# A change to a kernel

A Trainium2 kernel in raw Bass. Each change is traced through the code before it is run; then its result is given, and at the end why.

## The inputs

The reference program's inputs, by name, type and shape:

~~~text
x: float32 [4, 512, 256]
ctx_2048: float32 [4, 1601, 512]
mask_BxS2_if0: int32 [4, 1601]
L0_xattn_W_in: float32 [256, 256]
L0_xattn_b_in: float32 [256]
L0_xattn_g_res: float32 [256]
L0_xattn_g_init: float32 [512]
L0_ffn_gate_w: float32 [256, 8]
L0_ffn_w1: float32 [8, 256, 1024]
L0_ffn_w3: float32 [8, 256, 1024]
L0_ffn_w2: float32 [8, 1024, 256]
~~~

## The kernel

This version passes the check below. Parts that the changes do not touch are left out, as marked.

~~~python
import math
from contextlib import ExitStack
import numpy as np
import concourse.bass as bass
from concourse import mybir
P = 128
B, S, D = 4, 512, 256
S2, CD = 1601, 512
E, F = 8, 1024
T = B * S
TPB = S // P
PAIRS = TPB // 2
KD, KF = D // P, F // P
HALF = F // 2
EPS_LN, EPS_RMS, EPS_LOGP = 1e-5, 1e-5, 1e-3
BLOCKS = (2 * T + E * (P - 1) + E - 1) // P
assert BLOCKS == 39
STEP_PAIRS = BLOCKS // 2
TABLE = 1 + 2 * STEP_PAIRS + 3
PREV_BIT = 3
F_CHUNK, F_W2, F_W3, F_LOAD, F_RUN = (1 << n for n in range(6, 11))
CHUNK_BIT = 11
OUT_INIT = 32
CH = -(-S2 // P)
FULL = S2 // CH
RAW_SEM = 48
def build(nc, x, ctx, lens, w_in, b_in, g_res, g_init, gate_w, w1, w3, w2, out):
    f32, f32r, bf16 = mybir.dt.float32, mybir.dt.float32r, mybir.dt.bfloat16
    i32, u8, u32 = mybir.dt.int32, mybir.dt.uint8, mybir.dt.uint32
    ALU, ACT, AX = mybir.AluOpType, mybir.ActivationFunctionType, mybir.AxisListType
    ds = bass.ds
    logp = np.float32(-EPS_LOGP)
    dt = np.float32(-np.log(-np.expm1(logp)))
    a, c = float(np.exp(-dt)), float(np.exp(logp))
    decay = [c * a ** k for k in range(P) if c * a ** k >= float(np.finfo(np.float32).tiny)]
    stack = ExitStack()
    with stack:
        def sb(name, shape, dtype, on=stack):
            return on.enter_context(nc.sbuf_tensor(name, shape, dtype))
        def sem(name):
            return stack.enter_context(nc.semaphore(name))
        z_dram = nc.dram_tensor("z_rows", (T + P, D), f32, kind="Internal").ap()
        depool_dram = [nc.dram_tensor(f"depool_rows{b}", (S, D), f32, kind="Internal").ap() for b in range(B)]
# ... lines 44 to 58 left out
        UP = 2 * KD * F
        RAW = UP + KF * D
# ... lines 61 to 64 left out
        with ExitStack() as early:
            batch = sb("batch", [P, 4, TPB, D], f32, early)
            hn, hnT, zT = batch[:, 0], [batch[:, 1], batch[:, 2]], batch[:, 3]
            N_LIST = 2 * B * TPB
# ... lines 69 to 75 left out
        dep, hp = (t[:, :].rearrange("p (j d) -> p j d", d=D) for t in (gact, hmul))
        with ExitStack() as early:
            sb("first_slot", [P, 2, RAW], f32, early)
            x_all = sb("x_all", [P, B * TPB, D], f32, early)
            ctx_sb = sb("ctx_sb", [P, 2, TPB, CD], f32, early)
            z = sb("z", [P, 2, TPB, D], f32, early)
            onehot_lo = sb("onehot_lo", [P, 2, CH, P], bf16, early)
            lo_hot = ctx_sb[:, :, :, :].rearrange("p q j d -> p (q j d)")[:, 0:N_LIST * P // 2].bitcast(bf16)\
                .rearrange("p (n c) -> p n c", c=P)
            early_rows = onehot_lo[:, :, :, :].rearrange("p q k t -> p (q k t)")
            hi_eq = early_rows[:, 0:N_LIST * TABLE].rearrange("p (n c) -> p n c", c=TABLE)
            startm = early_rows[:, N_LIST * TABLE:N_LIST * (TABLE + 2 * E)].bitcast(f32)\
                .rearrange("p (n e) -> p n e", e=E)
        split = sb("split", [P, 2, 2, RAW], f32r)
        up_hi, up_lo = (split[:, :, n, 0:UP].rearrange("p s (m k f) -> p s m k f", m=2, k=KD) for n in range(2))
        split_chunk = split[:, :, :, :].rearrange("p s n (m c) -> p (s n m) c", m=3)
        dn_hi, dn_lo = (split[:, :, n, UP:RAW].rearrange("p s (k d) -> p s k d", k=KF) for n in range(2))
        iota_m8 = sb("iota_m8", [P, TPB], f32)
        sumsq = sb("sumsq", [P, 2, TPB], f32)
        st1 = sb("st1", [P, TPB, 6], f32)
        mv1 = sb("mv1", [P, TPB, 2], f32)
        vin = sb("vin", [P, 2 * TPB], f32)
        rs = sb("rs", [P, 2, 2 * TPB], f32)
        nb1 = sb("nb1", [P, TPB], f32)
        st2 = sb("st2", [P, TPB, 6], f32)
        mv2 = sb("mv2", [P, TPB, 2], f32)
        vin2 = sb("vin2", [P, TPB], f32)
        rs2 = sb("rs2", [P, TPB], f32)
        nb2 = sb("nb2", [P, TPB], f32)
        logits = sb("logits", [P, TPB, E], f32)
        top = sb("top", [P, TPB, 8], f32)
        topi = sb("topi", [P, TPB, 8], u32)
        topf = sb("topf", [P, 2, TPB], f32)
        oh = sb("oh", [P, 2, B * TPB, E], f32)
        picked = sb("picked", [P, TPB, E], bf16)
        gap = sb("gap", [P, TPB], f32)
        egap = sb("egap", [P, TPB], f32)
        den = sb("den", [P, TPB], f32)
        wts = sb("wts", [P, 2, B * TPB], f32)
        base = sb("base", [P, E], f32)
        posf = sb("posf", [P, TPB, E], f32)
        posm = sb("posm", [P, 2, TPB, E], f32)
        rank = sb("rank", [P, 2, B * TPB], i32)
        rank_lo = sb("rank_lo", [P, 2, B * TPB], i32)
        rank_hi = sb("rank_hi", [P, 2, B * TPB], i32)
        rank_lof = sb("rank_lof", [P, 2, B * TPB], f32)
        blk = sb("blk", [P, 2, B * TPB], f32)
        number = sb("number", [P, TABLE], f32)
        unused = sb("unused", [P, TABLE], f32)
        tiles_b = sb("tiles_b", [P, 2 * B * TPB], bf16)
        w_parts = sb("w_parts", [P, 3, 2 * B * TPB], bf16)
        w_rest = sb("w_rest", [P, 2, 2 * B * TPB], f32)
        idx_all = sb("idx_all", [P, TABLE], i32)
        w_all = sb("w_all", [P, TABLE], f32)
        NBC = B * CH
        with ExitStack() as early:
            ln_i = sb("ln_i", [P, B, CH], i32, early)
            ln_f = sb("ln_f", [P, 4, B, CH], f32, early)
            keep = sb("keep", [P, 4 * NBC], f32, early)
            ln_s = sb("ln_s", [P, 4, B, CH], f32, early)
            ln_c = sb("ln_c", [P, 4, NBC], i32, early)
            ln_t = sb("ln_t", [P, NBC], i32, early)
            ln_b = sb("ln_b", [P, 4, NBC], i32, early)
            ln_v = sb("ln_v", [P, 8, NBC], f32, early)
            ln_p = sb("ln_p", [P, 3, NBC], i32, early)
        dg = sb("dg", [P, 2, TPB, D], f32)
        onehot_hi = sb("onehot_hi", [P, NBC, TPB], bf16)
        bmask = sb("bmask", [P, B, TPB], bf16)
        plugf = sb("plugf", [P, B, TPB], f32)
        plugi = sb("plugi", [P, B * TPB], i32)
        n_i = sb("n_i", [P, E], i32)
        nblk = sb("nblk", [P, E], f32)
        cum = sb("cum", [P, E], f32)
        start = sb("start", [P, E], f32)
        stepm = sb("stepm", [P, 4, E], f32)
        steps = sb("steps", [P, 4], f32)
        low = sb("low", [P, 4], f32)
        fields = sb("fields", [P, 8], f32)
        weights = sb("weights", [P, 8], f32)
        word = sb("word", [P, 1], f32)
        table = sb("table", [1, TABLE], i32)
        blocks_i = sb("blocks_i", [1, 1], i32)
        gidx = sb("gidx", [P, 2], i32)
        wtok = sb("wtok", [P, 2], f32)
        itok = sb("itok", [P, 2], i32)
        xblk = sb("xblk", [P, 2, D], f32)
        xT_hi = sb("xT_hi", [P, 2, KD, P], f32r)
        xT_lo = sb("xT_lo", [P, 2, KD, P], f32r)
        yblk = sb("yblk", [P, 2, D], f32)
        iota_i = yblk[:, 0, 0:P].bitcast(i32)
        ids_i = yblk[:, 1, 0:T // P + 1].bitcast(i32)
        bank = [stack.enter_context(nc.psum_tensor(f"bank{n}", [P, HALF], f32)) for n in range(8)]
        pT, pH, pD = bank[0:2], bank[2:4], bank[4:6]
        p_logit = bank[6][:, 0:TPB * E]
        p_rank = bank[6][:, 64:64 + TPB * E]
        p_total = bank[6][:, 128:128 + E]
        p_prefix = bank[7][:, 0:4 * B]
        p_count = bank[7][:, 64:64 + B * TPB]
        p_plug = bank[7][:, 128:128 + B * TPB]
        p_idx = bank[7][:, 256:256 + 2 * TABLE]
        p_w = bank[5][:, 0:3 * TABLE]
        p_word = bank[4][0:1, 0:TABLE]
        p_win = bank[2]
        p_gate, p_lin = [bank[0], bank[2]], [bank[1], bank[3]]
        p_hT = bank[4:6]
        p_xT = bank[6][:, 0:D]
        p_y = bank[7][:, 0:D]
        names = """lens_in small_in consts keep_ready bytes_ready iota_ready wT_ready scan_ready prefix_ready
            carry_step onehot_ready count_ready bmask_ready plugmm_ready plug_ready gw_ready pad_ready
            ids_ready base_step affine_step sq_ready st1_ready mv1_ready vin_ready rs_ready nb1_ready
            hn_ready tn_ready hnT_ready hp_ready depmm_ready dep_ready hmm_ready xd_ready x1_ready
            st2_ready mv2_ready vin2_ready rs2_ready nb2_ready z_ready tz_ready zT_ready logit_mm
            logit_ready top_ready topi_ready topf_ready gap_ready egap_ready den_ready
            wts_ready oh_ready picked_ready rank_mm posf_ready posm_ready rank_ready
            lohot_ready hi_step tile_step part_step list_mm idx_step fields_ready word_ready word_mm
            blocks_ready bf16_ready idx_ready z_rows tbl_step table_ready
            raw_first raw_ready hi_ready lo_first lo_ready x1_rows added_rows
            up0_done up1_done silu0_done silu1_done h0_done h1_done th0_done th1_done
            hT0hi_ready hT0lo_ready hT1hi_ready hT1lo_ready xT_done xThi_ready xTlo_ready
            gidx_ready meta_ready y_done y_ready settled_pool settled_sp""".split()
        s = {n: sem(n) for n in names}
        x_in = [sem(f"x_in{b}") for b in range(B)]
        ctx_in = [sem(f"ctx_in{b}") for b in range(B)]
        dep_rows = [sem(f"dep_rows{b}") for b in range(B)]
        dg_in = [sem(f"dg_in{b}") for b in range(B)]
        z_out = [sem(f"z_out{b}") for b in range(B)]
        blk_in = [sem(f"blk_in{q}") for q in range(2)]
        block = stack.enter_context(nc.Block())
        def pair(t, n):
            return t[:, 2 * n:2 * n + 2, :].rearrange("p j d -> p (j d)")
        def raw_load(eng, e, slot, signal, parts=(0, 1, 2)):
            for m in parts:
                to = raw_dn[:, ds(slot, 1)] if m == 2 else raw_up[:, ds(slot, 1), m]
                eng.dma_start(to, (w1, w3, w2)[m][ds(e, 1)].rearrange("o (k p) n -> p (o k) n", p=P))\
                   .then_inc(signal, 16)
        def step_word(eng, i):
            entry, top = table[0:1, ds(i, 1)], (3 << CHUNK_BIT) - 1
            if eng is nc.tensor:
                return eng.value_load(entry).with_bounds(min_val=0, max_val=top)
            return eng.value_load(entry, min_val=0, max_val=top)
        def expert(word):
            return word & (E - 1)
        def chunk_of(word):
            return (word >> CHUNK_BIT).with_bounds(min_val=0, max_val=2)
        def expert_before(word):
            return (word >> PREV_BIT) & (E - 1)
        def settle(eng):
            eng.sem_inc(s[f"settled_{'pool' if eng is nc.gpsimd else 'sp'}"], 1)
        def over_steps(eng, body):
            body(0, 0, 0, step_word(eng, 0))
            with eng.Fori(0, STEP_PAIRS) as pair:
                word = step_word(eng, pair * 2 + 1)
                with eng.If(word & F_RUN):
                    body(pair * 2 + 1, 1, pair, word)
                    word = step_word(eng, pair * 2 + 2)
                    with eng.If(word & F_RUN):
                        body(pair * 2 + 2, 0, pair + 1, word)
        def block_count(eng):
            eng.wait_ge(s["blocks_ready"], 1)
            return eng.value_load(blocks_i[:, :], min_val=E, max_val=BLOCKS)
        def at_end(eng, blocks, drain):
            with eng.If(blocks & 1):
                drain(blocks - 1, 0)
            with eng.If((blocks + 1) & 1):
                drain(blocks - 1, 1)
        def split_hi(act, raw3, m):
            act.activation(split_chunk[:, ds(raw3 * 2 + m, 1)], raw_chunk[:, ds(raw3 + m, 1)], ACT.Copy)\
               .then_inc(s["hi_ready"], 1)
        def split_lo(dve, e, raw3, m, signal="lo_ready"):
            dve.wait_ge(s["hi_ready"], e * 3 + m + 1)
            dve.tensor_tensor(split_chunk[:, ds(raw3 * 2 + m + 3, 1)], raw_chunk[:, ds(raw3 + m, 1)],
                              split_chunk[:, ds(raw3 * 2 + m, 1)].bitcast(f32), ALU.subtract)\
               .then_inc(s[signal], 1)
        @block.sync
        def _(sp):
            sp.wait_ge(s["keep_ready"], 1)
            sp.dma_start(ln_i[0:FULL, :, :], lens[:, 0:FULL * CH].rearrange("b (p c) -> p b c", c=CH))\
              .then_inc(s["lens_in"], 16)
            sp.dma_start(ln_i[FULL:FULL + 1, :, 0:S2 - FULL * CH],
                         lens[:, FULL * CH:S2].unsqueeze(0)).then_inc(s["lens_in"], 16)
            def load_ctx(b):
                sp.dma_start(ctx_sb[:, b % 2], ctx[b, 0:S, :].rearrange("(j p) d -> p j d", p=P))\
                  .then_inc(ctx_in[b], 16)
            def load_x(b):
                sp.dma_start(x_all[:, b * TPB:(b + 1) * TPB, :], x[b].rearrange("(j p) d -> p j d", p=P))\
                  .then_inc(x_in[b], 16)
            load_x(0)
# ... lines 263 to 265 left out
            sp.dma_start(win[:, :, :], w_in.rearrange("(k p) n -> p k n", p=P)).then_inc(s["small_in"], 16)
            with nc.allow_non_contiguous_dma(reason="256 elements"):
                sp.dma_start(gres[:, :], g_res.rearrange("(k p) -> p k", p=P)).then_inc(s["small_in"], 16)
            sp.dma_start(gate[:, :, :], gate_w.rearrange("(k p) n -> p k n", p=P)).then_inc(s["small_in"], 16)
# ... lines 270 to 276 left out
            for k in range(B + 2):
                if k >= 2:
                    b = k - 2
                    sp.wait_ge(s["x1_ready"], PAIRS * (b + 1))
                    sp.dma_start(out[b * S:(b + 1) * S, :].rearrange("(j p) d -> p j d", p=P),
                                 x_all[:, b * TPB:(b + 1) * TPB, :]).then_inc(s["x1_rows"], 16)
                if k + 2 < B:
                    sp.wait_ge(s["hp_ready"], TPB * (k + 1))
                    sp.wait_ge(s["sq_ready"], TPB * (k + 1))
                    load_ctx(k + 2)
                if k < B:
                    sp.wait_ge(s["dep_ready"], PAIRS * (k + 1))
                    sp.dma_start(depool_dram[k].rearrange("(j p) d -> p j d", p=P), dep)\
                      .then_inc(dep_rows[k], 16)
                if k >= 2:
                    sp.wait_ge(s["z_ready"], TPB * (b + 1))
                    sp.dma_start(z_dram[b * S:(b + 1) * S, :].rearrange("(j p) d -> p j d", p=P), z[:, b % 2])\
                      .then_inc(z_out[b], 16)
                for e, m in parts[max(k - 1, 0):k] if k < B + 1 else parts[k - 1:]:
                    raw_load(sp, e, e, s["raw_ready"] if e else s["raw_first"], (m,))
            sp.wait_ge(s["lo_first"], 3)
            sp.wait_ge(s["raw_ready"], RAW_SEM)
            sp.wait_ge(s["xT_done"], 1)
            raw_load(sp, 2, 0, s["raw_ready"])
            sp.wait_ge(s["table_ready"], 1)
            def step(i, q, half, word):
                with sp.If(word & F_LOAD):
                    e = expert(word).with_bounds(min_val=0, max_val=E - 4)
                    sp.wait_ge(s["lo_ready"], e * 3 + 6)
                    settle(sp)
                    sp.wait_ge(s["raw_ready"], RAW_SEM * (e + 2))
                    settle(sp)
                    raw_load(sp, e + 3, (e + 1) & 1, s["raw_ready"])
            over_steps(sp, step)
        @block.gpsimd
        def _(pool):
            pool.memset(ident[:, :], 0.0).then_inc(s["affine_step"], 1)
            pool.memset(tri[:, :], 1.0).then_inc(s["affine_step"], 1)
            pool.memset(decayT[:, :], 0.0).then_inc(s["affine_step"], 1)
            pool.iota(iota_i, pattern=[[1, P]], base=0, channel_multiplier=0).then_inc(s["affine_step"], 1)
            pool.iota(ids_i, pattern=[[P, T // P + 1]], base=1, channel_multiplier=1)\
                .then_inc(s["affine_step"], 1)
            pool.memset(neg_half[:, :], -0.5).then_inc(s["affine_step"], 1)
            pool.wait_ge(s["affine_step"], 6)
            pool.affine_select(out=ident[:, :], in_=ident[:, :], compare_op=ALU.not_equal, fill=1.0,
                               base=0, pattern=[[-1, P]], channel_multiplier=1).then_inc(s["consts"], 1)
            pool.affine_select(out=tri[:, :], in_=tri[:, :], compare_op=ALU.is_gt, fill=0.0,
                               base=0, pattern=[[1, P]], channel_multiplier=-1).then_inc(s["consts"], 1)
            for k, v in enumerate(decay):
                if k:
                    pool.wait_ge(s["affine_step"], 6 + k)
                pool.affine_select(out=decayT[:, :], in_=decayT[:, :], compare_op=ALU.not_equal, fill=v,
                                   base=-k, pattern=[[1, 2 * P]], channel_multiplier=-1)\
                    .then_inc(s["affine_step"], 1)
            def pad_out():
                pool.wait_ge(s["pad_ready"], 1)
                for n in range(2):
                    pool.dma_start(out[T + n * P // 2:T + (n + 1) * P // 2, :], zeros[0:P // 2, :])\
                        .then_inc(s["added_rows"], OUT_INIT // 2)
            def pow1(b):
                pool.wait_ge(s["vin_ready"], 2 * (b + 1))
                pool.tensor_tensor(rs[:, b % 2], vin[:, :], neg_half[:, :], ALU.pow).then_inc(s["rs_ready"], 1)
            def gather(b):
                pool.wait_ge(s["plug_ready"], 1)
                pool.wait_ge(dep_rows[b], 16)
                if b >= 2:
                    pool.wait_ge(s["xd_ready"], b - 1)
                for j in range(TPB):
                    n = b * TPB + j
                    pool.indirect_dma_start(dg[:, b % 2, j, :], None, depool_dram[b][:, :],
                                            bass.IndirectOffsetOnAxis(ap=plugi[:, n:n + 1], axis=0))\
                        .then_inc(dg_in[b], 16)
            def pow2(b):
                pool.wait_ge(s["vin2_ready"], b + 1)
                pool.tensor_tensor(rs2[:, :], vin2[:, :], neg_half[:, 0:TPB], ALU.pow)\
                    .then_inc(s["rs2_ready"], 1)
            for k in range(B + 2):
                if k < B:
                    pow1(k)
                if k == 0:
                    pad_out()
                if 1 <= k <= B:
                    gather(k - 1)
                if k >= 2:
                    pow2(k - 2)
            pool.wait_ge(s["hi_step"], 1)
            pool.wait_ge(s["bf16_ready"], 14)
            half = slice(0, B * TPB)
            pool.tensor_tensor(hi_idx[:, half, 1, :], hi_eq[:, half, :],
                               tiles_b[:, half].unsqueeze(2).broadcast_to([P, B * TPB, TABLE]), ALU.mult)\
                .then_inc(s["tile_step"], 1)
            def block_rows(i, q):
                pool.wait_ge(s["gidx_ready"], i + 1)
                settle(pool)
                pool.indirect_dma_start(xblk[:, q, :], None, z_dram[:, :],
                                        bass.IndirectOffsetOnAxis(ap=gidx[:, q:q + 1], axis=0))\
                    .then_inc(blk_in[q], 16)
            def add_rows(i, q):
                pool.wait_ge(s["y_ready"], i + 2)
                pool.wait_ge(s["added_rows"], OUT_INIT + 16 * i)
                settle(pool)
                pool.indirect_dma_start(out[:, :], bass.IndirectOffsetOnAxis(ap=itok[:, q:q + 1], axis=0),
                                        yblk[:, q, :], None, compute_op=ALU.add).then_inc(s["added_rows"], 16)
            pool.wait_ge(s["z_rows"], 16)
            for b in range(B):
                pool.wait_ge(z_out[b], 16)
            pool.wait_ge(s["sq_ready"], B * TPB)
            block_rows(0, 0)
            block_rows(1, 1)
            blocks = block_count(pool)
            pool.wait_ge(s["table_ready"], 1)
            pool.wait_ge(s["xT_done"], 1)
            block_rows(2, 0)
            pool.wait_ge(s["x1_rows"], 16 * B)
            def step(i, q):
                pool.wait_ge(s["xT_done"], i + 2)
                block_rows(i + 3, 1 - q)
                if not isinstance(i, int):
                    add_rows(i - 1, 1 - q)
            step(0, 0)
            with pool.Fori(0, STEP_PAIRS) as pair:
                with pool.If(step_word(pool, pair * 2 + 1) & F_RUN):
                    step(pair * 2 + 1, 1)
                    with pool.If(step_word(pool, pair * 2 + 2) & F_RUN):
                        step(pair * 2 + 2, 0)
            at_end(pool, blocks, add_rows)
# ... lines 403 to 408 left out
        def _(act):
            def squares(b):
                act.wait_ge(ctx_in[b], 16)
                for j in range(TPB):
                    n = b * TPB + j
                    if n >= 2:
                        act.wait_ge(s["sq_ready"], n - 1)
                    act.activation(xblk[:, n % 2, :].bitcast(bf16), ctx_sb[:, b % 2, j, :], ACT.Square,
                                   accum_out=sumsq[:, b % 2, j:j + 1]).then_inc(s["sq_ready"], 1)
            def norm_first(b):
                act.wait_ge(s["nb1_ready"], b + 1)
                for j in range(TPB):
                    if b >= 1:
                        act.wait_ge(s["tn_ready"], TPB * b)
                    act.activation(hn[:, j, :], x_all[:, b * TPB + j, :], ACT.Identity,
                                   scale=rs[:, b % 2, TPB + j:TPB + j + 1], bias=nb1[:, j:j + 1])\
                       .then_inc(s["hn_ready"], 1)
            def transposed_first(b):
                if b >= 2:
                    act.wait_ge(s["hmm_ready"], TPB * (b - 1))
                for n in range(PAIRS):
                    act.wait_ge(s["tn_ready"], b * TPB + 2 * n + 2)
                    act.activation(pair(hnT[b % 2], n), pT[n][:, :], ACT.Copy)\
                       .then_inc(s["hnT_ready"], 1)
            def norm_second(b):
                act.wait_ge(s["nb2_ready"], b + 1)
                if b >= 2:
                    act.wait_ge(z_out[b - 2], 16)
                    act.wait_ge(s["tz_ready"], TPB * (b - 1))
                for j in range(TPB):
                    act.activation(z[:, b % 2, j, :], x_all[:, b * TPB + j, :], ACT.Identity,
                                   scale=rs2[:, j:j + 1], bias=nb2[:, j:j + 1]).then_inc(s["z_ready"], 1)
            def transposed_second(b):
                if b >= 1:
                    act.wait_ge(s["logit_mm"], b)
                for n in range(PAIRS):
                    act.wait_ge(s["tz_ready"], b * TPB + 2 * n + 2)
                    act.activation(pair(zT, n), pT[n][:, :], ACT.Copy)\
                       .then_inc(s["zT_ready"], 1)
            def exp_gap(b):
                act.wait_ge(s["gap_ready"], b + 1)
                act.activation(egap[:, :], gap[:, :], ACT.Exp).then_inc(s["egap_ready"], 1)
# ... lines 451 to 477 left out
            def xT(i, q):
                act.wait_ge(s["xT_done"], i + 1)
                act.activation(xT_hi[:, q], p_xT, ACT.Copy).then_inc(s["xThi_ready"], 1)
            def hT(i, q, half):
                act.wait_ge(s[f"th{half}_done"], i + 1)
                act.activation(hT_hi[:, q, half * KF // 2:(half + 1) * KF // 2], p_hT[half][:, :], ACT.Copy)\
                   .then_inc(s[f"hT{half}hi_ready"], 1)
            def silu(i, half):
                act.wait_ge(s[f"up{half}_done"], i + 1)
                act.activation(gact[:, half * HALF:(half + 1) * HALF], p_gate[half][:, :], ACT.Silu)\
                   .then_inc(s[f"silu{half}_done"], 1)
            def y(i, q):
                act.wait_ge(s["y_done"], i + 1)
                act.wait_ge(s["added_rows"], OUT_INIT + 16 * (i - 1))
                act.wait_ge(s["meta_ready"], i + 1)
                act.activation(yblk[:, q, :], p_y, ACT.Copy, scale=wtok[:, q:q + 1]).then_inc(s["y_ready"], 1)
            def step(i, q, half, word):
# ... lines 495 to 500 left out
                hT(i, q, 0)
                with act.If(word & F_CHUNK):
                    e = expert(word)
                    act.wait_ge(s["raw_ready"], RAW_SEM * (e + 1))
                    raw3 = ((e + 1) & 1) * 3
                    split_hi(act, raw3, chunk_of(word))
                    with act.If(word & F_W2):
                        with act.If(word & F_W3):
                            split_hi(act, raw3, 1)
                        if later:
# ... lines 511 to 514 left out
            def drain(i, q):
                hT(i, q, 1)
                y(i, q)
# ... lines 518 to 523 left out
        def _(dve):
            dve.memset(ln_i[:, :, :], 0).then_inc(s["keep_ready"], 1)
            dve.memset(keep[:, :], 1.0).then_inc(s["keep_ready"], 1)
            dve.wait_ge(s["keep_ready"], 2)
            dve.memset(keep[:, :].rearrange("p (n c) -> p n c", c=CH)[:, :, 0:1], 0.0).then_inc(s["keep_ready"], 1)
            dve.memset(zeros[:, :], 0.0).then_inc(s["pad_ready"], 1)
            dve.memset(base[:, :], 0.0).then_inc(s["base_step"], 1)
# ... lines 531 to 543 left out
            for r in range(2):
                dve.tensor_copy(tiles_b[:, r * B * TPB:(r + 1) * B * TPB], iota_f[:, 0:B * TPB])\
                   .then_inc(s["bf16_ready"], 1)
            low, high, lowok, lowneg, ok0, ok1, ok, hif = (ln_v[:, n_, :] for n_ in range(8))
            def lengths():
                dve.wait_ge(s["lens_in"], 32)
                dve.wait_ge(s["keep_ready"], 3)
                dve.tensor_copy(ln_f[:, :, :, :], ln_i[:, :, :].bitcast(u8).rearrange("p b (c k) -> p k b c", k=4))\
                   .then_inc(s["bytes_ready"], 1)
                dve.wait_ge(s["bytes_ready"], 1)
                dve.tensor_tensor_scan(ln_s[:, :, :, :].rearrange("p k b c -> p (k b c)"), keep[:, :],
                                       ln_f[:, :, :, :].rearrange("p k b c -> p (k b c)"), 0.0, ALU.mult, ALU.add)\
                   .then_inc(s["scan_ready"], 1)
                dve.wait_ge(s["prefix_ready"], 1)
                dve.tensor_tensor(ln_c[:, :, :].rearrange("p k (b c) -> p (k b) c", c=CH),
                                  ln_s[:, :, :, :].rearrange("p k b c -> p (k b) c"),
                                  p_prefix.unsqueeze(2).broadcast_to([P, 4 * B, CH]), ALU.add)\
                   .then_inc(s["carry_step"], 1)
                n = 1
                for k in range(4):
                    dve.wait_ge(s["carry_step"], n)
                    dve.tensor_scalar(ln_b[:, k, :], ln_c[:, k, :], 255, None, ALU.bitwise_and)\
                       .then_inc(s["carry_step"], 1)
                    n += 1
                    if k < 3:
                        dve.tensor_scalar(ln_t[:, :], ln_c[:, k, :], 8, None, ALU.logical_shift_right)\
                           .then_inc(s["carry_step"], 1)
                        dve.wait_ge(s["carry_step"], n + 1)
                        dve.tensor_tensor(ln_c[:, k + 1, :], ln_c[:, k + 1, :], ln_t[:, :], ALU.add)\
                           .then_inc(s["carry_step"], 1)
                        n += 2
                idx, lo_i, hi_i = (ln_p[:, n_, :] for n_ in range(3))
                dve.wait_ge(s["carry_step"], n)
                dve.scalar_tensor_tensor(low, ln_b[:, 1, :], 256.0, ln_b[:, 0, :], ALU.mult, ALU.add)\
                   .then_inc(s["carry_step"], 1)
                dve.scalar_tensor_tensor(high, ln_b[:, 3, :], 256.0, ln_b[:, 2, :], ALU.mult, ALU.add)\
                   .then_inc(s["carry_step"], 1)
                dve.wait_ge(s["carry_step"], n + 2)
# ... lines 582 to 597 left out
                dve.wait_ge(s["iota_ready"], 3)
                dve.tensor_tensor(onehot_hi[:, :, :], iota_m8[:, :].unsqueeze(1).broadcast_to([P, NBC, TPB]),
                                  hif.unsqueeze(2).broadcast_to([P, NBC, TPB]), ALU.is_equal)\
                   .then_inc(s["onehot_ready"], 1)
            def position(b):
                if b >= 2:
                    dve.wait_ge(s["count_ready"], b - 1)
                for k in range(CH):
                    n = b * CH + k
                    ins = dve.tensor_scalar(onehot_lo[:, b % 2, k, :], iota_b[:, :], low[:, n:n + 1], None,
                                            ALU.is_equal)
                ins.then_inc(s["onehot_ready"], 1)
            def plugs():
                dve.wait_ge(s["count_ready"], B)
                dve.tensor_scalar(bmask[:, :, :].rearrange("p b j -> p (b j)"), p_count, 0.5, None, ALU.is_gt)\
                   .then_inc(s["bmask_ready"], 1)
            def plugs_end():
                dve.wait_ge(s["plugmm_ready"], 1)
                dve.tensor_scalar(plugf[:, :, :].rearrange("p b j -> p (b j)"), p_plug, -1.0, 0.0, ALU.add, ALU.max)\
                   .then_inc(s["bmask_ready"], 1)
                dve.wait_ge(s["bmask_ready"], 2)
                dve.tensor_scalar(plugi[:, :], plugf[:, :, :].rearrange("p b j -> p (b j)"), float(S2 - 1), None,
                                  ALU.min).then_inc(s["plug_ready"], 1)
            def stats_first(b):
                dve.wait_ge(x_in[b], 16)
                for j in range(TPB):
                    dve.bn_stats(st1[:, j, :], x_all[:, b * TPB + j, :]).then_inc(s["st1_ready"], 1)
                dve.wait_ge(s["st1_ready"], TPB * (b + 1))
                for j in range(TPB):
                    dve.bn_aggr(mv1[:, j, :], st1[:, j, :]).then_inc(s["mv1_ready"], 1)
                dve.wait_ge(s["sq_ready"], TPB * (b + 1))
                if b >= 1:
                    dve.wait_ge(s["rs_ready"], b)
                dve.tensor_scalar(vin[:, 0:TPB], sumsq[:, b % 2, :], 1.0 / CD, EPS_RMS, ALU.mult, ALU.add)\
                   .then_inc(s["vin_ready"], 1)
                dve.wait_ge(s["mv1_ready"], TPB * (b + 1))
                dve.tensor_scalar(vin[:, TPB:2 * TPB], mv1[:, :, 1], 1.0 + EPS_RMS, EPS_LN * EPS_RMS,
                                  ALU.mult, ALU.add).then_inc(s["vin_ready"], 1)
            def norm_first(b):
                dve.wait_ge(s["rs_ready"], b + 1)
                if b >= 1:
                    dve.wait_ge(s["hn_ready"], TPB * b)
                dve.scalar_tensor_tensor(nb1[:, :], mv1[:, :, 0], -1.0, rs[:, b % 2, TPB:2 * TPB],
                                         ALU.mult, ALU.mult).then_inc(s["nb1_ready"], 1)
                dve.wait_ge(ctx_in[b], 16)
                if b == 0:
                    dve.wait_ge(s["small_in"], 16 * 5)
                if b >= 1:
                    dve.wait_ge(s["depmm_ready"], TPB * b)
                for j in range(TPB):
                    dve.scalar_tensor_tensor(hp[:, j, :], ctx_sb[:, b % 2, j, 0:D], rs[:, b % 2, j:j + 1],
                                             ginit[:, :], ALU.mult, ALU.mult).then_inc(s["hp_ready"], 1)
            def depooled(b):
                if b >= 1:
                    dve.wait_ge(dep_rows[b - 1], 16)
                for n in range(PAIRS):
                    dve.wait_ge(s["depmm_ready"], b * TPB + 2 * n + 2)
                    dve.tensor_tensor(dep[:, 2 * n:2 * n + 2, :], pD[n][:, :].rearrange("p (j d) -> p j d", d=D),
                                      bin_[:, :].unsqueeze(1).broadcast_to([P, 2, D]), ALU.add)\
                       .then_inc(s["dep_ready"], 1)
            def second(b):
                dve.wait_ge(dg_in[b], 16 * TPB)
                dve.wait_ge(s["hn_ready"], TPB * (b + 1))
                flat = x_all[:, b * TPB:(b + 1) * TPB, :].rearrange("p j d -> p (j d)")
                dve.tensor_tensor(flat, flat, dg[:, b % 2].rearrange("p j d -> p (j d)"), ALU.add)\
                   .then_inc(s["xd_ready"], 1)
                dve.wait_ge(s["xd_ready"], b + 1)
                xb = x_all[:, b * TPB:(b + 1) * TPB, :]
                for n in range(PAIRS):
                    dve.wait_ge(s["hmm_ready"], b * TPB + 2 * n + 2)
                    dve.tensor_tensor(pair(xb, n), pair(xb, n), pH[n][:, :], ALU.add).then_inc(s["x1_ready"], 1)
                for j in range(TPB):
                    dve.wait_ge(s["x1_ready"], b * PAIRS + j // 2 + 1)
                    dve.bn_stats(st2[:, j, :], x_all[:, b * TPB + j, :]).then_inc(s["st2_ready"], 1)
                dve.wait_ge(s["st2_ready"], TPB * (b + 1))
                for j in range(TPB):
                    dve.bn_aggr(mv2[:, j, :], st2[:, j, :]).then_inc(s["mv2_ready"], 1)
                dve.wait_ge(s["mv2_ready"], TPB * (b + 1))
                if b >= 1:
                    dve.wait_ge(s["z_ready"], TPB * b)
                dve.tensor_scalar(vin2[:, :], mv2[:, :, 1], EPS_LN, None, ALU.add).then_inc(s["vin2_ready"], 1)
            def norm_second(b):
                dve.wait_ge(s["rs2_ready"], b + 1)
                dve.scalar_tensor_tensor(nb2[:, :], mv2[:, :, 0], -1.0, rs2[:, :], ALU.mult, ALU.mult)\
                   .then_inc(s["nb2_ready"], 1)
            def route(b):
                dve.wait_ge(s["logit_mm"], b + 1)
                dve.tensor_copy(logits[:, :, :].rearrange("p j e -> p (j e)"), p_logit).then_inc(s["logit_ready"], 1)
                dve.wait_ge(s["logit_ready"], b + 1)
                for j in range(TPB):
                    dve.max(top[:, j, :], logits[:, j, :]).then_inc(s["top_ready"], 1)
                dve.wait_ge(s["top_ready"], TPB * (b + 1))
                for j in range(TPB):
                    dve.max_index(topi[:, j, :], top[:, j, :], logits[:, j, :]).then_inc(s["topi_ready"], 1)
                dve.tensor_tensor(gap[:, :], top[:, :, 1], top[:, :, 0], ALU.subtract).then_inc(s["gap_ready"], 1)
                dve.wait_ge(s["topi_ready"], TPB * (b + 1))
                if b >= 1:
                    dve.wait_ge(s["oh_ready"], b)
                dve.tensor_copy(topf[:, :, :], topi[:, :, 0:2].rearrange("p j r -> p r j")).then_inc(s["topf_ready"], 1)
                dve.wait_ge(s["topf_ready"], b + 1)
                tiles = slice(b * TPB, (b + 1) * TPB)
                dve.tensor_tensor(oh[:, :, tiles, :], iota_f[:, 0:E].unsqueeze(1).unsqueeze(1)
                                  .broadcast_to([P, 2, TPB, E]),
                                  topf[:, :, :].unsqueeze(3).broadcast_to([P, 2, TPB, E]),
                                  ALU.is_equal).then_inc(s["oh_ready"], 1)
                dve.wait_ge(s["oh_ready"], b + 1)
                dve.tensor_tensor(picked[:, :, :], oh[:, 0, tiles], oh[:, 1, tiles], ALU.add)\
                   .then_inc(s["picked_ready"], 1)
            def places(b):
                tiles = slice(b * TPB, (b + 1) * TPB)
                dve.wait_ge(s["egap_ready"], b + 1)
                dve.tensor_scalar(den[:, :], egap[:, :], 1.0, None, ALU.add).then_inc(s["den_ready"], 1)
                dve.wait_ge(s["den_ready"], b + 1)
                dve.reciprocal(wts[:, 0, tiles], den[:, :]).then_inc(s["wts_ready"], 1)
                dve.wait_ge(s["wts_ready"], 2 * b + 1)
                dve.tensor_tensor(wts[:, 1, tiles], egap[:, :], wts[:, 0, tiles], ALU.mult)\
                   .then_inc(s["wts_ready"], 1)
                dve.wait_ge(s["rank_mm"], b + 1)
                dve.wait_ge(s["base_step"], 1 + b)
# ... lines 717 to 737 left out
            def place_rows(b):
                tiles = slice(b * TPB, (b + 1) * TPB)
                dve.wait_ge(s["rank_ready"], 5 * (b + 1))
                for r in range(2):
                    for j in range(b * TPB, (b + 1) * TPB):
                        ins = dve.tensor_scalar(lo_hot[:, r * B * TPB + j, :], iota_b[:, :], rank_lof[:, r, j:j + 1],
                                                None, ALU.is_equal)
                    ins.then_inc(s["lohot_ready"], 1)
            def scale_win():
                dve.wait_ge(s["small_in"], 16 * 5)
                dve.wait_ge(s["wT_ready"], 1)
                for k in range(KD):
                    dve.tensor_scalar(win[:, k, :], p_win[:, k * D:(k + 1) * D], gres[:, k:k + 1], None, ALU.mult)\
                       .then_inc(s["gw_ready"], 1)
# ... lines 752 to 766 left out
            for k in range(2, B + 3):
# ... lines 768 to 788 left out
                if k == B:
                    dve.wait_ge(s["hp_ready"], B * TPB)
                    dve.wait_ge(s["sq_ready"], B * TPB)
            places(B - 1)
            count = [0]
            def tbl(ins):
                count[0] += 1
                ins.then_inc(s["tbl_step"], 1)
                dve.wait_ge(s["tbl_step"], count[0])
# ... lines 798 to 885 left out
            def weight_rows(r):
                dve.wait_ge(s["part_step"], 5)
                for n in range(3):
                    dve.tensor_tensor(hi_w[:, halves[r], n, :], hi_eq[:, halves[r], :],
                                      w_parts[:, n, halves[r]].unsqueeze(2).broadcast_to(full3), ALU.mult)\
                       .then_inc(s["hi_step"], 1)
            def weights_out():
                dve.wait_ge(s["list_mm"], 2)
                dve.tensor_copy(w_all[:, :], p_w[:, 2 * TABLE:3 * TABLE]).then_inc(s["idx_ready"], 1)
                for n in (1, 0):
                    dve.wait_ge(s["idx_ready"], 3 - n)
                    dve.tensor_tensor(w_all[:, :], w_all[:, :], p_w[:, n * TABLE:(n + 1) * TABLE], ALU.add)\
                       .then_inc(s["idx_ready"], 1)
            def xT(i, q):
                dve.wait_ge(s["xThi_ready"], i + 1)
                dve.tensor_tensor(xT_lo[:, q].rearrange("p k t -> p (k t)"), p_xT,
                                  xT_hi[:, q].bitcast(f32).rearrange("p k t -> p (k t)"), ALU.subtract)\
                   .then_inc(s["xTlo_ready"], 1)
            def h(i, part):
                cols = slice(part * HALF, (part + 1) * HALF)
                dve.wait_ge(s[f"silu{part}_done"], i + 1)
                if not isinstance(i, int) or i > 0:
                    dve.wait_ge(s[f"th{part}_done"], i)
                dve.tensor_tensor(hmul[:, cols], gact[:, cols], p_lin[part][:, :], ALU.mult)\
                   .then_inc(s[f"h{part}_done"], 1)
            def hT(i, q, part):
                ks = slice(part * KF // 2, (part + 1) * KF // 2)
                dve.wait_ge(s[f"hT{part}hi_ready"], i + 1)
                dve.tensor_tensor(hT_lo[:, q, ks].rearrange("p k t -> p (k t)"), p_hT[part][:, :],
                                  hT_hi[:, q, ks].bitcast(f32).rearrange("p k t -> p (k t)"), ALU.subtract)\
                   .then_inc(s[f"hT{part}lo_ready"], 1)
            def next_index(i, q, half):
                dve.wait_ge(blk_in[q], 16 * half)
                dve.tensor_copy(gidx[:, q:q + 1], idx_all[:, ds(i, 1)]).then_inc(s["gidx_ready"], 1)
            def meta(i, q):
                dve.wait_ge(s["idx_ready"], 4)
                dve.wait_ge(s["added_rows"], OUT_INIT + 16 * (i - 1))
                dve.tensor_copy(wtok[:, q:q + 1], w_all[:, ds(i, 1)])
                dve.tensor_copy(itok[:, q:q + 1], idx_all[:, ds(i, 1)]).then_inc(s["meta_ready"], 1)
            def first_up(part):
                cols = slice(part * HALF, (part + 1) * HALF)
                dve.wait_ge(s["hi_ready"], 2)
                dve.tensor_tensor(up_lo[:, 0, :, :, cols], raw_up[:, 0, :, :, cols],
                                  up_hi[:, 0, :, :, cols].bitcast(f32), ALU.subtract)\
                   .then_inc(s["lo_first"], 1)
            def step(i, q, half, word):
# ... lines 932 to 945 left out
                if not later:
                    split_lo(dve, 0, 0, 2, "lo_first")
                    dve.wait_ge(s["lo_first"], 3)
                    dve.sem_inc(s["lo_ready"], 1)
                with dve.If(word & F_CHUNK):
                    e = expert(word)
                    raw3 = ((e + 1) & 1) * 3
                    split_lo(dve, e + 1, raw3, chunk_of(word))
                    with dve.If(word & F_W2):
                        with dve.If(word & F_W3):
                            split_lo(dve, e + 1, raw3, 1)
                        split_lo(dve, e + 1, raw3, 2)
# ... lines 958 to 967 left out
            def drain(i, q):
                hT(i, q, 1)
                meta(i, q)
# ... lines 971 to 974 left out
        def _(pe):
            def prefix():
                pe.wait_ge(s["consts"], 2)
                pe.wait_ge(s["scan_ready"], 1)
                pe.matmul(p_prefix, tri[:, :], ln_s[:, :, :, CH - 1].rearrange("p k b -> p (k b)"),
                          start=True, stop=True).then_inc(s["prefix_ready"], 1)
            def boundaries(b):
                pe.wait_ge(s["onehot_ready"], b + 2)
                for k in range(CH):
                    mm = pe.matmul(p_count[:, b * TPB:(b + 1) * TPB], onehot_lo[:, b % 2, k, :],
                                   onehot_hi[:, b * CH + k, :], start=(k == 0), stop=(k == CH - 1))
                mm.then_inc(s["count_ready"], 1)
            def plugs():
                pe.wait_ge(s["bmask_ready"], 1)
                pe.wait_ge(s["bf16_ready"], 12)
                flat = bmask[:, :, :].rearrange("p b j -> p (b j)")
                pe.matmul(p_plug, tri_b[:, :], flat, start=True, stop=False)
                pe.matmul(p_plug, ident_b[:, :], flat, start=False, stop=False)
                for j in range(TPB - 1):
                    more = TPB - 1 - j
                    mm = pe.matmul(p_plug.rearrange("p (b j) -> p b j", j=TPB)[:, :, j + 1:TPB], ones_b[:, :],
                                   bmask[:, :, j:j + 1].broadcast_to([P, B, more]),
                                   start=False, stop=(j == TPB - 2))
                mm.then_inc(s["plugmm_ready"], 1)
            def transposes(src, j, signal):
                for k in range(KD):
                    mm = pe.transpose(pT[j // 2][:, (j % 2) * D + k * P:(j % 2) * D + (k + 1) * P],
                                      src[:, j, k * P:(k + 1) * P], ident[:, :])
                mm.then_inc(signal, 1)
            def first(b):
                if b == 0:
                    pe.wait_ge(s["affine_step"], 6 + len(decay))
                if b >= 1:
                    pe.wait_ge(s["dep_ready"], PAIRS * b)
                for j in range(TPB):
                    pe.wait_ge(s["hp_ready"], b * TPB + j + 1)
                    acc = pD[j // 2][:, (j % 2) * D:(j % 2 + 1) * D]
                    mm = pe.matmul(acc, decayT[:, 0:P], hp[:, j, :], start=True, stop=(j == 0))
                    if j:
                        mm = pe.matmul(acc, decayT[:, P:2 * P], hp[:, j - 1, :], start=False, stop=True)
                    mm.then_inc(s["depmm_ready"], 1)
                if 1 <= b <= 2:
                    pe.wait_ge(s["hnT_ready"], PAIRS * b)
                elif b > 2:
                    pe.wait_ge(s["zT_ready"], PAIRS * (b - 2))
                for j in range(TPB):
                    pe.wait_ge(s["hn_ready"], b * TPB + j + 1)
                    transposes(hn, j, s["tn_ready"])
            def through_win(b):
                if b == 0:
                    pe.wait_ge(s["gw_ready"], KD)
                else:
                    pe.wait_ge(s["x1_ready"], PAIRS * b)
                for j in range(TPB):
                    pe.wait_ge(s["hnT_ready"], b * PAIRS + j // 2 + 1)
                    for k in range(KD):
                        mm = pe.matmul(pH[j // 2][:, (j % 2) * D:(j % 2 + 1) * D],
                                       hnT[b % 2][:, j, k * P:(k + 1) * P], win[:, k, :],
                                       start=(k == 0), stop=(k == KD - 1))
                    mm.then_inc(s["hmm_ready"], 1)
            def router(b):
                pe.wait_ge(s["hnT_ready"], PAIRS * min(b + 3, B))
                if b >= 1:
                    pe.wait_ge(s["zT_ready"], PAIRS * b)
                for j in range(TPB):
                    pe.wait_ge(s["z_ready"], b * TPB + j + 1)
                    transposes(z[:, b % 2], j, s["tz_ready"])
            def logits_of(b):
                if b >= 1:
                    pe.wait_ge(s["base_step"], 1 + b)
                for j in range(TPB):
                    pe.wait_ge(s["zT_ready"], b * PAIRS + j // 2 + 1)
                    for k in range(KD):
                        mm = pe.matmul(p_logit[:, j * E:(j + 1) * E], zT[:, j, k * P:(k + 1) * P], gate[:, k, :],
                                       start=(k == 0), stop=(k == KD - 1))
                mm.then_inc(s["logit_mm"], 1)
            def ranks(b):
                pe.wait_ge(s["picked_ready"], b + 1)
                pe.matmul(p_rank, tri_b[:, :], picked[:, :, :].rearrange("p j e -> p (j e)"), start=True, stop=False)
                for j in range(TPB - 1):
                    more = TPB - 1 - j
                    pe.matmul(p_rank.rearrange("p (j e) -> p j e", e=E)[:, j + 1:TPB, :], ones_b[:, :],
                              picked[:, j:j + 1, :].broadcast_to([P, more, E]), start=False, stop=(j == TPB - 2))
                for j in range(TPB):
                    mm = pe.matmul(p_total, ones_b[:, :], picked[:, j, :], start=(j == 0), stop=(j == TPB - 1))
                mm.then_inc(s["rank_mm"], 1)
            def lists(acc, rows, steps):
                for r in range(2):
                    pe.wait_ge(s["hi_step"], steps[r])
                    for n in range(r * B * TPB, (r + 1) * B * TPB):
                        mm = pe.matmul(acc, lo_hot[:, n, :], rows[:, n].rearrange("p v c -> p (v c)"),
                                       start=(n == 0), stop=(n == N_LIST - 1))
                mm.then_inc(s["list_mm"], 1)
# ... lines 1068 to 1101 left out
            def three(acc, x_hi, x_lo, w_hi, w_lo, start, stop):
                for n, (xp, wp) in enumerate(((x_hi, w_hi), (x_hi, w_lo), (x_lo, w_hi))):
                    for out_, w_ in zip(acc, wp):
                        mm = pe.matmul(out_, xp, w_, start=start and n == 0, stop=stop and n == 2)
                return mm
            def xT(i, q, half):
                pe.wait_ge(blk_in[q], 16 * (half + 1))
                for k in range(KD):
                    mm = pe.transpose(p_xT[:, k * P:(k + 1) * P], xblk[:, q, k * P:(k + 1) * P], ident[:, :])
                mm.then_inc(s["xT_done"], 1)
            def up(slot, q, part):
                def weights(t, k):
                    return [t[:, ds(slot, 1), m, k, part * HALF:(part + 1) * HALF].rearrange("p o f -> p (o f)")
                            for m in range(2)]
                for k in range(KD):
                    mm = three((p_gate[part][:, :], p_lin[part][:, :]), xT_hi[:, q, k, :], xT_lo[:, q, k, :],
                               weights(up_hi, k), weights(up_lo, k), k == 0, k == KD - 1)
                mm.then_inc(s[f"up{part}_done"], 1)
            def hT(i, part):
                pe.wait_ge(s[f"h{part}_done"], i + 1)
                for k in range(KF // 2):
                    f0 = (part * KF // 2 + k) * P
                    mm = pe.transpose(p_hT[part][:, k * P:(k + 1) * P], hmul[:, f0:f0 + P], ident[:, :])
                mm.then_inc(s[f"th{part}_done"], 1)
# ... lines 1126 to 1158 left out
            def drain(i, q):
                hT(i, 1)
                down(i, q, E - 1, (E - 1) & 1, by_halves=True)
# ... lines 1162 to 1166 left out
_INS = ["x", "ctx_2048", "mask_BxS2_if0", "L0_xattn_W_in", "L0_xattn_b_in", "L0_xattn_g_res", "L0_xattn_g_init",
        "L0_ffn_gate_w", "L0_ffn_w1", "L0_ffn_w3", "L0_ffn_w2"]
def kernel(**inputs):
    import numpy as _np
    import concourse.bacc as _bacc
    from concourse import mybir as _mybir
    from concourse.bass_utils import run_bass_kernel_spmd as _run
    nc = _bacc.Bacc("TRN2", target_bir_lowering=False, num_devices=1)
    arrays, args = {}, []
    for name in _INS:
        a = _np.ascontiguousarray(inputs[name])
        arrays[f"in_{name}"] = a
        args.append(nc.dram_tensor(f"in_{name}", a.shape, _mybir.dt.from_np(a.dtype), kind="ExternalInput").ap())
    args.append(nc.dram_tensor("out_0", (T + P, D), _mybir.dt.float32, kind="ExternalOutput").ap())
# ... lines 1181 to 1184 left out
~~~

## The check

Each version is built for the chip and then run in the instruction-level simulator with its race detector on. The run must end, and the outputs must be finite and agree with the reference within bounds. A version can fail by a data race, a semaphore race, a deadlock, NaN or inf, wrong values, a read of memory that it has not written, or a refusal by the build. The simulator fills memory that was never written with NaN and refuses most reads of bytes that still belong to an earlier tile. The race detector takes semaphore waits and drains, with what follows from them, as order. Queue order serves between TensorE's matmuls and transposes, except in the row-tile case below; on another engine it does not order a compute instruction's write after an earlier compute instruction's read, whatever the distance. It also counts as data races, when nothing orders them, two engines on one PSUM bank and 32-partition quadrant, reads included; two matmuls from different row tiles of one tiling mode into one bank and quadrant; and two Pool instructions in which different Q7 cores both read or both write the same 16 partitions, the cores being counted from each operand's start partition. A wait on an engine's compute instruction covers its earlier compute instructions. Most reads of SBUF or PSUM bytes last written under another tensor's name are refused, padding included.

## Change 1, to the kernel above

~~~diff
--- before.py
+++ after.py
@@ -128,17 +128,15 @@
         idx_all = sb("idx_all", [P, TABLE], i32)
         w_all = sb("w_all", [P, TABLE], f32)
         NBC = B * CH
-        with ExitStack() as early:
-            ln_i = sb("ln_i", [P, B, CH], i32, early)
-            ln_f = sb("ln_f", [P, 4, B, CH], f32, early)
-            keep = sb("keep", [P, 4 * NBC], f32, early)
-            ln_s = sb("ln_s", [P, 4, B, CH], f32, early)
-            ln_c = sb("ln_c", [P, 4, NBC], i32, early)
-            ln_t = sb("ln_t", [P, NBC], i32, early)
-            ln_b = sb("ln_b", [P, 4, NBC], i32, early)
-            ln_v = sb("ln_v", [P, 8, NBC], f32, early)
-            ln_p = sb("ln_p", [P, 3, NBC], i32, early)
-        dg = sb("dg", [P, 2, TPB, D], f32)
+        ln_i = sb("ln_i", [P, B, CH], i32)
+        ln_f = sb("ln_f", [P, 4, B, CH], f32)
+        keep = sb("keep", [P, 4 * NBC], f32)
+        ln_s = sb("ln_s", [P, 4, B, CH], f32)
+        ln_c = sb("ln_c", [P, 4, NBC], i32)
+        ln_t = sb("ln_t", [P, NBC], i32)
+        ln_b = sb("ln_b", [P, 4, NBC], i32)
+        ln_v = sb("ln_v", [P, 8, NBC], f32)
+        ln_p = sb("ln_p", [P, 3, NBC], i32)
         onehot_hi = sb("onehot_hi", [P, NBC, TPB], bf16)
         bmask = sb("bmask", [P, B, TPB], bf16)
         plugf = sb("plugf", [P, B, TPB], f32)
@@ -183,7 +181,7 @@
         names = """lens_in small_in consts keep_ready bytes_ready iota_ready wT_ready scan_ready prefix_ready
             carry_step onehot_ready count_ready bmask_ready plugmm_ready plug_ready gw_ready pad_ready
             ids_ready base_step affine_step sq_ready st1_ready mv1_ready vin_ready rs_ready nb1_ready
-            hn_ready tn_ready hnT_ready hp_ready depmm_ready dep_ready hmm_ready xd_ready x1_ready
+            hn_ready tn_ready hnT_ready hp_ready depmm_ready dep_ready hmm_ready x1_ready
             st2_ready mv2_ready vin2_ready rs2_ready nb2_ready z_ready tz_ready zT_ready logit_mm
             logit_ready top_ready topi_ready topf_ready gap_ready egap_ready den_ready
             wts_ready oh_ready picked_ready rank_mm posf_ready posm_ready rank_ready
@@ -339,13 +337,13 @@
             def gather(b):
                 pool.wait_ge(s["plug_ready"], 1)
                 pool.wait_ge(dep_rows[b], 16)
-                if b >= 2:
-                    pool.wait_ge(s["xd_ready"], b - 1)
+                pool.wait_ge(s["mv1_ready"], TPB * (b + 1))
+                pool.wait_ge(s["hn_ready"], TPB * (b + 1))
                 for j in range(TPB):
                     n = b * TPB + j
-                    pool.indirect_dma_start(dg[:, b % 2, j, :], None, depool_dram[b][:, :],
-                                            bass.IndirectOffsetOnAxis(ap=plugi[:, n:n + 1], axis=0))\
-                        .then_inc(dg_in[b], 16)
+                    pool.indirect_dma_start(x_all[:, n, :], None, depool_dram[b][:, :],
+                                            bass.IndirectOffsetOnAxis(ap=plugi[:, n:n + 1], axis=0),
+                                            compute_op=ALU.add).then_inc(dg_in[b], 16)
             def pow2(b):
                 pool.wait_ge(s["vin2_ready"], b + 1)
                 pool.tensor_tensor(rs2[:, :], vin2[:, :], neg_half[:, 0:TPB], ALU.pow)\
@@ -657,11 +655,6 @@
                        .then_inc(s["dep_ready"], 1)
             def second(b):
                 dve.wait_ge(dg_in[b], 16 * TPB)
-                dve.wait_ge(s["hn_ready"], TPB * (b + 1))
-                flat = x_all[:, b * TPB:(b + 1) * TPB, :].rearrange("p j d -> p (j d)")
-                dve.tensor_tensor(flat, flat, dg[:, b % 2].rearrange("p j d -> p (j d)"), ALU.add)\
-                   .then_inc(s["xd_ready"], 1)
-                dve.wait_ge(s["xd_ready"], b + 1)
                 xb = x_all[:, b * TPB:(b + 1) * TPB, :]
                 for n in range(PAIRS):
                     dve.wait_ge(s["hmm_ready"], b * TPB + 2 * n + 2)
~~~

### Trace

1. Hunks in order.
 - Hunk 1: the nine `ln_*`/`keep` tensors move from the `early` stack to the outer stack, and `dg` is gone.
 - Hunk 2: the semaphore name `xd_ready` is removed.
 - Hunk 3: `gather(b)` loses its `xd_ready` wait and gains waits on `mv1_ready` and `hn_ready`. Its four indirect DMAs now target `x_all[:, n, :]` with `compute_op=ALU.add`; `dg_in[b]` is still raised by 16 each.
 - Hunk 4: `second(b)` loses its `hn_ready` wait, the DVE add of `dg`, and the `xd_ready` increment and wait.

2. Space. CH = 13 and NBC = 52. In bytes per partition: `ln_i` 208, `ln_f` 832, `keep` 832, `ln_s` 832, `ln_c` 832, `ln_t` 208, `ln_b` 832, `ln_v` 1664, `ln_p` 624, in all 6864. Before, these bytes were released and `dg` (2·4·256·4 = 8192) began at the same place and covered them all, so that stretch cost 8192. It now costs 6864, which is 1328 bytes less before any padding. The later tensors move down and the build has no new shortage. The nine tensors no longer share bytes with anything, so no name conflict arises from them.

3. Legality of the new DMA. It is issued from GpSimd, is indirect, and accumulates fp32 into fp32. The Trainium skill's DMA page ties accumulation to SWDGE and speaks of accumulating DMAs, direct or indirect, in HBM or SBUF. Source rows are 256 floats and each destination `x_all[:, n, :]` is [128, 256], the same shape `dg[:, b % 2, j, :]` had. The partition is dim 0 and the last dim is contiguous. The index operand `plugi[:, n:n + 1]` is unchanged. The duplicate warning concerns destinations: here repeated plug indices repeat only a source row, and every partition of the destination is named once. No addend is lost.

4. Is the old x data in place before the read-modify-write? For b = 0, `load_x(0)` raises `x_in[0]` to 16; DVE waits for 16, runs four `bn_stats`, waits `st1_ready` 4, and runs four `bn_aggr` that raise `mv1_ready` to 4. Pool waits `mv1_ready` for `TPB * (b + 1)` = 4. The load and all DVE statistics reads are therefore before the add. For b = 2 the value is 12 and for b = 3 it is 16, with the same chain. Only DVE's in-order `bn_aggr` raises it.

5. Is the ACT read finished? `norm_first(b)` reads `x_all[:, b * TPB + j, :]` and raises `hn_ready` once per j. Pool waits for 4, 8, 12, 16. Each threshold is the last increment of batch b, so all four reads have ended before the first of the four DMAs. The order is closed by `pool.wait_ge(s["hn_ready"], TPB * (b + 1))`.

6. Is the DVE update after the accumulate? `second(b)` waits `dg_in[b]` at 64, and exactly four DMAs raise it by 16. The DMA page warns about two transfers sharing a semaphore at an intermediate count; 64 is the full sum, so all have landed. The four destinations are disjoint, so the page's warning on accumulates that meet another access of the same bytes does not apply among them. The removed DVE `hn_ready` wait is implied: DVE waits on DMAs issued after Pool waited on it.

7. Neighbours of the removed add. The pair loop waits `hmm_ready` and writes `pair(xb, n)` as x + plug + pH. Before, (x + dg) then + pH; now the first sum is made by the DMA. The arithmetic order is the same. `x1_ready` still gates `bn_stats` into `st2` and SP's copy to `out`. The `xd_ready` wait stood between two DVE writes; only the DMA write remains, and `dg_in` covers it.

8. What did the `xd_ready` wait on Pool protect? It guarded reuse of `dg[:, b % 2]`, which no longer exists. Did `pow1` or `pow2` lean on it? `pow2(b)` waits `vin2_ready` b + 1, and DVE before that waits `z_ready` TPB·b, covering ACT's reads of `rs2`; DVE's own `nb2` read must precede in its stream. `pow1(b)` waits `vin_ready`, whose DVE stream follows its earlier `hn_ready` wait in `norm_first`. That second ordering depends on DVE's loop, partly left out and untouched. Pool's new waits only add order.

9. Reuse of `x_all` bytes. `split` (2·2·6144·4 = 98304 bytes) begins where `first_slot` began, and `x_all` sits at 49152 to 65536 of that region, under the second slot. The gather's writes end before `second(b)` completes, so any guard by `x1_ready` or `x1_rows` covers them too. The last readers, `norm_second` and the `out` copy, are unchanged.

10. Deadlock: can the new waits close a cycle? Pool at k runs `pow1(k)`, `gather(k-1)`, `pow2(k-2)`. At k = 1, `gather(0)` needs `hn_ready` 4: ACT `norm_first(0)` needs `nb1_ready` 1, which needs `rs_ready` 1 from `pow1(0)`, issued earlier. `mv1_ready` 4 likewise precedes that.

11. At k = 3, `gather(2)` needs `hn_ready` 12: `nb1_ready` 3 from `pow1(2)`, already issued, and `tn_ready` 8 from PE `first(1)`. `dep_rows[2]` already needs `depmm_ready` 12 from `first(2)`, which PE reaches only after `first(1)`, if PE takes the batches in order. So the PE part adds nothing new. At k = 4, `gather(3)` needs `tn_ready` 12 from `first(2)`, implied likewise by `dep_rows[3]`.

12. The ACT order remains. A cycle would need ACT to run `norm_second(b-1)` before `norm_first(b)`, since `pow2(b-1)` follows `gather(b)`, which now waits for `hn_ready`. The ACT loop is left out. Printed waits point the other way: `router(0)` needs `hnT_ready` 6, that is `transposed_first(2)` before `transposed_second(0)`, and `router(1)` needs 8. Pool's own schedule also places `pow1(k)` beside `pow2(k-2)`, two batches apart. No printed line gives a cycle, though the ACT order cannot be fully confirmed.

13. Other uses of `dg` or `xd_ready` in the printed lines: none remain. Left-out lines cannot be checked.

14. Weighing. Space shrinks, and the accumulate is legal by the DMA page. The riskiest access is the read-modify-write of `x_all`, closed before by the `mv1_ready` and `hn_ready` waits and after by `dg_in[b]` at 64. The residue is the unseen ACT order. The forecast is that the version passes.

Verdict before the run: it passes the check (chance of passing: 86 in 100).

### Result

The version passed the check. It also gave the right result on a Trainium2 chip.

## Why change 1 passed

A near version failed with a data race:

~~~text
RaceCondition: Single-core race (core 0)
WRITE(ln_f) without proper synchronization with prior op WRITE(weights) which is DVE instruction #12, but this WRITE is only synchronized with DVE instructions through #8.
Prior Instruction I-1244 : DVE Memset out=[dt.float32@weights_set:[[8, 128], [1, 1]]] mode=Const constant=1065353216  update:S[bf16_ready]++1
Current Instruction I-1259 : DVE TensorCopy wait:S[keep_ready]>=3 out=[dt.float32@ln_f_set:[[208, 128], [1, 208]]] in=[dt.uint8@ln_i_set:[[208, 128], [1, 4], [4, 52]]]  update:S[bytes_ready]++1
~~~

From that version to this one:

~~~diff
--- before.py
+++ after.py
@@ -129,14 +129,13 @@
         w_all = sb("w_all", [P, TABLE], f32)
         NBC = B * CH
-        with ExitStack() as early:
-            ln_i = sb("ln_i", [P, B, CH], i32, early)
-            ln_f = sb("ln_f", [P, 4, B, CH], f32, early)
-            keep = sb("keep", [P, 4 * NBC], f32, early)
-            ln_s = sb("ln_s", [P, 4, B, CH], f32, early)
-            ln_c = sb("ln_c", [P, 4, NBC], i32, early)
-            ln_t = sb("ln_t", [P, NBC], i32, early)
-            ln_b = sb("ln_b", [P, 4, NBC], i32, early)
-            ln_v = sb("ln_v", [P, 8, NBC], f32, early)
-            ln_p = sb("ln_p", [P, 3, NBC], i32, early)
+        ln_i = sb("ln_i", [P, B, CH], i32)
+        ln_f = sb("ln_f", [P, 4, B, CH], f32)
+        keep = sb("keep", [P, 4 * NBC], f32)
+        ln_s = sb("ln_s", [P, 4, B, CH], f32)
+        ln_c = sb("ln_c", [P, 4, NBC], i32)
+        ln_t = sb("ln_t", [P, NBC], i32)
+        ln_b = sb("ln_b", [P, 4, NBC], i32)
+        ln_v = sb("ln_v", [P, 8, NBC], f32)
+        ln_p = sb("ln_p", [P, 3, NBC], i32)
         onehot_hi = sb("onehot_hi", [P, NBC, TPB], bf16)
         bmask = sb("bmask", [P, B, TPB], bf16)
~~~

The easiest place to break is the scratch of `lengths()`. In the passing kernel `dg`, 8192 bytes, was allocated right after the `early` stack closed and covered all 6864 bytes of `ln_i` to `ln_p`. It was first written by a gather that waits for `plug_ready`, long after `lengths()`.

The near version has no `dg` but keeps that stack, so `onehot_hi` and the small tensors fall on the scratch. Counted without padding, `weights` starts 896 bytes in and `ln_f` covers 208 to 1040. The message names that pair: the memset of `weights`, DVE #12, and the TensorCopy into `ln_f`, which comes after waits for `lens_in` and `keep_ready` and is ordered only through #8. By the check's rule, queue order on DVE does not serve. Here `ln_f = sb("ln_f", [P, 4, B, CH], f32)` on the outer stack gives the scratch its own bytes.

The accumulate into `x_all` is closed before by `pool.wait_ge(s["mv1_ready"], TPB * (b + 1))` and `pool.wait_ge(s["hn_ready"], TPB * (b + 1))`, and after by `dve.wait_ge(dg_in[b], 16 * TPB)`. The Trainium skill's DMA page puts accumulation on GpSimd and asks for such waits around it.

The trace in hindsight. The deciding step is 2. It counted 6864 bytes under the 8192 of `dg` and found that the nine tensors share bytes with nothing; the recount agrees. It did not say what would follow if only `dg` went, which the near version shows. Steps 4 to 6 close the accumulate with the right values. Steps 8, 11 and 12 rested on loops left out, and step 12 leaned on a guess about the ACT order; step 13 could not see the left-out lines. The pass settles these doubts for the check, and the chip gave the right result as well.

To carry over. When a raw Bass change deletes a tensor allocated just after a released scratch stack, work out which later tensors now fall on the scratch bytes and whether a semaphore orders their first writes against the scratch's use. When a DVE add becomes an accumulating DMA, check waits for every earlier writer and reader of the destination, and the full completion count before the next access.
